# A change to a kernel

A Trainium2 kernel in raw Bass. Each change is traced through the code before it is run; then its result is given, and at the end why.

## The inputs

The reference program's inputs, by name, type and shape:

~~~text
x: float32 [10000, 128]
adj: float32 [10000, 10000]
L0_gnn_item_feat: float32 [10000, 128]
L0_gnn_W_item: float32 [128, 128]
L0_gnn_b_item: float32 [128]
L0_gnn_W_user: float32 [128, 128]
L0_gnn_b_user: float32 [128]
L1_gnn_W: float32 [128, 128]
L1_gnn_a: float32 [256, 1]
~~~

## The kernel

This version passes the check below. Parts that the changes do not touch are left out, as marked.

~~~python
from contextlib import ExitStack
import concourse.bass as bass
from concourse import mybir
ALU = mybir.AluOpType
ACT = mybir.ActivationFunctionType
F32 = mybir.dt.float32
U8 = mybir.dt.uint8
U32 = mybir.dt.uint32
AX_X = mybir.AxisListType.X
P = 128
D = 128
Q = 32
A = P // Q
IB = 512
TPB = IB // P
SB = 2 * IB
SPC = 8
LN_EPS = 1e-5
SLOPE = 0.2
F_CAP = 75.0
EMPTY = 1e-18
LOWEST = -3.0e38
def resnorm_two_graph_layers(nc, x, adj, item, w_item, b_item, w_user, b_user, w_att, a_att, out):
    N = x.shape[0]
    NB = N // IB
    TAIL = N - NB * IB
    TG = -(-TAIL // Q)
    TW = TG * Q
    STEPS = -(-N // P)
    WIN = STEPS * Q
    BASE = [0, WIN, 2 * WIN, N - WIN]
    DUP = 3 * WIN - BASE[3]
    NC = -(-STEPS // SPC)
    LS = STEPS - (NC - 1) * SPC
    NP = NB * IB + IB
    HC = NC // 2
    RAW = 5
    HG = IB // Q // 2
    PW = 2 * SPC * Q
    UPB = NC
    HALVES = 2 * NC
    NK = (NB + 1) // 2
    KW = IB + TAIL
    TZ = D + 2
    OD = D + 1
    SG = 4
    SGROUPS = -(-STEPS // SG)
    S1 = 64
    SPLIT = STEPS - 2 * SPC
    ITEM_GROUPS = [(0,), (1,), (2,)] + [(c, c + 1) for c in range(3, NC - 1, 2)] + [(NC - 1,)]
    WB = IB // 4
    assert NC % 2 == 0 and NB % 2 == 1 and UPB % RAW == 0 and 0 < DUP < P and TG > HG and NK == NC
    assert TAIL == 2 * P + 16 and S1 % SG == 0 and BASE[3] + S1 * Q <= NB * IB and BASE[3] + Q * Q <= (NB - 2) * IB
    def steps_of(c):
        return SPC if c < NC - 1 else LS
    with ExitStack() as ctx:
        def sb(name, shape, dt=F32):
            return ctx.enter_context(nc.sbuf_tensor(name, shape, dt))
        def sem(name):
            return ctx.enter_context(nc.semaphore(name))
        mask_dram = nc.dram_tensor("mask_scratch", [NB + 1, P, NC * WB], U32, kind="Internal").ap()
        x1_dram = nc.dram_tensor("x1_scratch", [NP, D], F32, kind="Internal").ap()
        t_dram = nc.dram_tensor("t_scratch", [1, NP], F32, kind="Internal").ap()
        s_dram = nc.dram_tensor("s_scratch", [1, NP], F32, kind="Internal").ap()
# ... lines 65 to 68 left out
        sums, quot, relu_p, exp_n, x1_in = (area_h[:, 2 * uw + i * SB:2 * uw + (i + 1) * SB] for i in range(5))
# ... lines 70 to 88 left out
        area_s = sb("area_s", [P, 4, IB])
        x_in = area_s[:, 0, :]
        x_t, yz = area_s[:, 1, :], area_s[:, 2, :]
        x1_rows = area_s[:, 3, :].rearrange("p (t d) -> p t d", d=D)
        o_out = area_s[:, 0:2, :].rearrange("p b (t d) -> p (b t) d", d=D)
# ... lines 94 to 97 left out
        ident = z_right[:, 0:P]
        ones = sb("ones", [P, P])
        drop_last = sb("drop_last", [P, P])
        w_in = sb("w_in", [P, 3, D])
        w_t = sb("w_t", [P, 3, D])
        a_cols = sb("a_cols", [P, 2])
# ... lines 104 to 111 left out
        empty_sums = sb("empty_sums", [P, 1])
        ts_col = sb("ts_col", [P, 2, TPB])
        ts_row = sb("ts_row", [2 * TPB, P])
        t_max = sb("t_max", [P, NB + 2])
        t_part = sb("t_part", [P, 1])
# ... lines 117 to 122 left out
        c_col = sb("c_col", [P, STEPS])
        den_inv = sb("den_inv", [P, 2 * TPB])
        stats = sb("stats", [P, 2 * TPB, 6])
        mv = sb("mv", [P, 2 * TPB, 2])
        std_o = sb("std_o", [P, 2 * TPB])
        rstd_o = sb("rstd_o", [P, 2 * TPB])
        mean_r = sb("mean_r", [P, 2 * TPB])
        banks = [ctx.enter_context(nc.psum_tensor(f"bank{i}", [P, IB], F32)) for i in range(8)]
        acc1 = banks[0:2]
        ps_z, ps_tst = banks[3:5], banks[5]
        item_banks = (banks[4:6], banks[2:4])
        h_banks = (banks[0:2], banks[6:8])
        ps_setup = banks[6:8]
        acc2 = (banks[0:2], banks[2:4])
        ps_out = banks[4:7]
        ps_top = banks[7]
        weights_loaded = sem("weights_loaded")
        constants_made = sem("constants_made")
        weights_turned = sem("weights_turned")
# ... lines 142 to 148 left out
        vectors_loaded = sem("vectors_loaded")
# ... lines 150 to 166 left out
        masks_stored = [sem("masks_stored0"), sem("masks_stored1")]
        x_loaded = sem("x_loaded")
        x_turned = sem("x_turned")
        relu_done = sem("relu_done")
        residual_added = sem("residual_added")
# ... lines 172 to 231 left out
        def blocks(eng, body):
            body(0, 0, IB, True)
            body(1, 1, IB, False)
            body(2, 0, IB, False)
            with eng.Fori(3, NB - 1, 2) as k:
                body(k, 1, IB, False)
                body(k + 1, 0, IB, False)
            body(NB, 1, TW, False)
        def super_blocks(eng, body):
            body(0, 0, SB, True)
            body(1, 1, SB, False)
            with eng.Fori(1, NK // 2 - 1) as half:
                body(2 * half, 0, SB, False)
                body(2 * half + 1, 1, SB, False)
            body(NK - 2, 0, SB, False)
            body(NK - 1, 1, KW, False)
        def is_first(k):
            return isinstance(k, int) and k == 0
        def tiles_of(width):
            return [(t, min(P, width - t * P)) for t in range(-(-width // P))]
        PARTS = [(0, IB // P), (IB // P, len(tiles_of(KW)))]
        def last_rows(n):
            return min(P, KW - n * P)
        def last_sums_at(t):
            return (ps_out[t // 2], (t % 2) * OD) if t < PARTS[0][1] else (ps_out[2], (t - PARTS[1][0]) * OD)
        def prob_of(k, b):
            late = isinstance(k, int) and k == NK - 1 and b >= SPLIT + SPC
            return prob_late[:, b - SPLIT - SPC, :] if late else prob[:, b % SPC, :]
        def load_adjacency(eng, k, u, width, quarters):
            pair, half, slot = u // 2, u % 2, u % RAW
            cols = PW if pair < HC - 1 else (SPC + LS) * Q
            if u >= RAW:
                v = u - RAW
                eng.wait_ge(half_turned, k * HALVES + 4 * (v // 2) + v % 2 + 3)
            elif not is_first(k):
                v = u + UPB - RAW
                eng.wait_ge(half_turned, (k - 1) * HALVES + 4 * (v // 2) + v % 2 + 3)
            for a in quarters:
                lo = BASE[a] + pair * PW
                if half == 0 or width == IB:
                    src = adj[bass.ds(k * IB + half * HG * Q, HG * Q), lo:lo + cols].rearrange("(g i) w -> i g w", i=Q)
                    dst = raw[a * Q:(a + 1) * Q, slot, :, 0:cols]
                else:
                    rows = TAIL - HG * Q
                    src = adj[N - rows:N, lo:lo + cols]
                    dst = raw[a * Q:a * Q + rows, slot, 0, 0:cols]
                eng.dma_start(dst, src).then_inc(adj_loaded[slot], 16)
        def load_items(eng, group, quarters):
            chunks = ITEM_GROUPS[group]
            n = steps_of(chunks[0])
            for a in quarters:
                lo = BASE[a] + chunks[0] * SPC * Q
                rows = item[lo:lo + len(chunks) * n * Q, :]
                home = h[a * Q:(a + 1) * Q, chunks[0] * SPC:chunks[0] * SPC + len(chunks) * n, :]
                if n == SPC:
                    rows = rows.rearrange("(c j s) d -> j c (s d)", c=len(chunks), j=Q)
                    home = home.rearrange("p (c s) d -> p c (s d)", c=len(chunks))
                else:
                    rows = rows.rearrange("(s j) d -> j s d", j=Q)
                eng.dma_start(home, rows).then_inc(item_loaded[group], 16)
        @block.sync
        def _(sp):
            sp.dma_start(w_in[:, 0, :], w_item).then_inc(w_item_loaded, 16)
            load_items(sp, 0, (0, 1))
            sp.dma_start(vectors[:, 0:D], b_item.rearrange("(a d) -> a d", a=1)).then_inc(vectors_loaded, 16)
            sp.dma_start(vectors[:, D:3 * D], a_att.rearrange("d a -> a d")).then_inc(vectors_loaded, 16)
            sp.dma_start(vectors[:, 3 * D:4 * D], b_user.rearrange("(a d) -> a d", a=1)).then_inc(vectors_loaded, 16)
            for group in range(1, len(ITEM_GROUPS)):
                load_items(sp, group, (0, 1))
            for u in range(RAW):
                load_adjacency(sp, 0, u, IB, (0, 1))
            for n, w in ((1, w_user), (2, w_att)):
                sp.dma_start(w_in[:, n, :], w).then_inc(weights_loaded, 16)
            sp.dma_start(x_in.rearrange("p (t d) -> p t d", d=D), x[0:IB, :].rearrange("(t p) d -> p t d", p=P)).then_inc(x_loaded, 16)
            def load_x(k, width):
                sp.wait_ge(x_turned, k)
                blocks_in = x_in.rearrange("p (b f) -> p b f", f=Q)
                for a in range(A):
                    cols = slice(a * Q, (a + 1) * Q)
                    if width == IB:
                        src = x[bass.ds(k * IB, IB), cols].rearrange("(b i) f -> i b f", i=Q)
                        sp.dma_start(blocks_in[a * Q:(a + 1) * Q, :, :], src).then_inc(x_loaded, 16)
                    else:
                        full = TAIL // Q
                        src = x[NB * IB:NB * IB + full * Q, cols].rearrange("(b i) f -> i b f", i=Q)
                        sp.dma_start(blocks_in[a * Q:(a + 1) * Q, 0:full, :], src).then_inc(x_loaded, 16)
                        rest = TAIL - full * Q
                        sp.dma_start(blocks_in[a * Q:a * Q + rest, full, :], x[N - rest:N, cols]).then_inc(x_loaded, 16)
            def block_loads(k, par, width, first):
                for u in range(UPB):
                    if first and u < RAW:
                        continue
                    if u == 0:
                        load_x(k, width)
                    load_adjacency(sp, k, u, width, (0, 1))
            blocks(sp, block_loads)
            def load_mask(k, par):
                for half in range(2):
                    src = mask_dram[bass.ds(2 * k + half, 1), :, :].rearrange("o p (c w) -> (o p) c w", w=WB)
                    sp.dma_start(packed_in[:, par, :, half * WB:(half + 1) * WB], src).then_inc(mask_loaded[par], 16)
            def load_x1(k):
                if not is_first(k):
                    sp.wait_ge(residual2_added, k)
                sp.dma_start(x1_in.rearrange("p (t d) -> p t d", d=D),
                             x1_dram[bass.ds(k * SB, SB), :].rearrange("(t p) d -> p t d", p=P)).then_inc(x1_loaded, 16)
            def load_t(part):
                for lo in ((0,) if part == 0 else (Q, 2 * Q)):
                    n = min(STEPS, lo + Q) - lo
                    for a in range(A):
                        src = t_dram[:, BASE[a] + lo * Q:BASE[a] + (lo + n) * Q].rearrange("o (s j) -> (o s) j", j=Q)
                        sp.dma_start(t_blocks[a * Q:a * Q + n, lo:lo + Q], src).then_inc(t_loaded[part], 16)
            def load_right(part):
                lo, hi = ((0, S1 // 2), (S1 // 2, S1), (S1, STEPS))[part]
                for a in range(A):
                    rows = x1_dram[BASE[a] + lo * Q:BASE[a] + hi * Q, :]
                    sp.dma_start(awh[a * Q:(a + 1) * Q, lo:hi, :], rows.rearrange("(s j) d -> j s d", j=Q)).then_inc(awh_loaded[part], 16)
            last = NB * HALVES
            sp.wait_ge(h_ready, NC)
# ... lines 350 to 367 left out
            sp.wait_ge(s_stored_dram, 16 * (NB + 1))
            sp.dma_start(f_row[:, SB:NP], s_dram[:, SB:NP].to_broadcast([P, NP - SB])).then_inc(s_loaded[1], 16)
            for half in range(2):
                sp.wait_ge(masks_stored[half], 16 * (NB + 1))
            def layer2(k, par, width, first):
                if not (isinstance(k, int) and k >= NK - 1):
                    if not (isinstance(k, int) and k >= NK - 2):
                        sp.wait_ge(mask_unpacked, (k + 1) * NC)
                        load_mask(k + 2, par)
                    load_x1(k + 1)
# ... lines 378 to 386 left out
        def _(pool):
            nc.gpsimd.memset(ones[:, :], 1.0).then_inc(constants_made, 1)
            nc.gpsimd.memset(ident, 0.0).then_inc(constants_made, 1)
            pool.wait_ge(constants_made, 2)
# ... lines 391 to 403 left out
                                    pattern=[[0, P]], channel_multiplier=1).then_inc(constants_made, 1)
            pool.wait_ge(constants_made, 6)
            nc.gpsimd.affine_select(out=drop_last[:, :], in_=drop_last[:, :], compare_op=ALU.not_equal, fill=0.0, base=2 - 2 * P,
                                    pattern=[[1, P]], channel_multiplier=1).then_inc(constants_made, 1)
            whole = DUP // Q
            pool.wait_ge(constants_made, 7)
            nc.gpsimd.memset(bit_inv[3 * Q:P, 0:whole], 0.0).then_inc(constants_made, 1)
            pool.wait_ge(constants_made, 8)
            nc.gpsimd.memset(bit_inv[3 * Q:3 * Q + DUP % Q, whole:whole + 1], 0.0).then_inc(constants_made, 1)
            pool.wait_ge(constants_made, 9)
            pool.wait_ge(h_ready, 1)
            nc.gpsimd.memset(h[3 * Q:P, 0:whole, :], 0.0).then_inc(h_cleared, 1)
            pool.wait_ge(h_cleared, 1)
            nc.gpsimd.memset(h[3 * Q:3 * Q + DUP % Q, whole:whole + 1, :], 0.0).then_inc(h_cleared, 1)
        @block.tensor
        def _(pe):
            def item_transposes(c):
                for group, chunks in enumerate(ITEM_GROUPS):
                    if c == chunks[0]:
                        pe.wait_ge(item_loaded[group], 16 * A)
                if c >= 2:
                    pe.wait_ge(item_turned_sb, c - 1)
                order = ident.rearrange("p (a g j) -> p g a j", a=A, j=Q // SPC) if steps_of(c) == SPC else ident
                for s in range(steps_of(c)):
                    to = item_banks[c % 2][s // 4][:, (s % 4) * P:(s % 4 + 1) * P]
                    mm = nc.tensor.transpose(to, h[:, c * SPC + s, :], order)
                mm.then_inc(item_turned, 1)
            def h_products(c):
                n = steps_of(c)
                pe.wait_ge(item_turned_sb, c + 1)
                if c >= 2:
                    pe.wait_ge(h_ready, c - 1)
                for s in range(n):
                    mm = nc.tensor.matmul(h_banks[c % 2][s // 4][:, (s % 4) * D:(s % 4 + 1) * D],
                                          item_t[:, c % 2, s * P:(s + 1) * P], w_t[:, 0, :], start=True, stop=True)
                mm.then_inc(h_product, 1)
            def keep_busy(bank, n):
                for _ in range(n):
                    nc.tensor.matmul(bank[:, 0:P], ones[:, :], ones[:, :], start=True, stop=True)
            pe.wait_ge(constants_made, 1)
            keep_busy(banks[1], 13)
            pe.wait_ge(constants_made, 3)
            pe.wait_ge(w_item_loaded, 16)
            nc.tensor.transpose(ps_setup[0][:, 0:D], w_in[:, 0, :], ident).then_inc(w_item_turned, 1)
            item_transposes(0)
            item_transposes(1)
            pe.wait_ge(vectors_loaded, 48)
            nc.tensor.matmul(ps_setup[1][:, 0:D], ones[0:1, :], vectors[0:1, 0:D], start=True, stop=True)
            for n, lo in enumerate((2 * D, D, 3 * D)):
                mm = nc.tensor.matmul(ps_setup[1][:, D + n:D + n + 1], vectors[0:1, lo:lo + D], ones[0:1, 0:1], start=True, stop=True)
            mm.then_inc(vectors_spread, 1)
            pe.wait_ge(w_item_turned_sb, 1)
            for c in range(NC):
                if 1 <= c < NC - 1:
                    item_transposes(c + 1)
                if c == 1:
                    pe.wait_ge(vectors_sb, 1)
                h_products(c)
            def weight_products(c):
                if c == 4:
                    pe.wait_ge(weights_loaded, 16 * 2)
                    for n in (1, 2):
                        mm = nc.tensor.transpose(banks[3 + n][:, 0:D], w_in[:, n, :], ident)
                    mm.then_inc(weights_turned, 1)
                if c == 5:
                    pe.wait_ge(x_loaded, 16)
                    for t in range(TPB):
                        mm = nc.tensor.transpose(banks[2][:, t * P:(t + 1) * P], x_in[:, t * D:(t + 1) * D], ident)
                    mm.then_inc(first_x_turned, 1)
                if c == 6:
                    pe.wait_ge(weights_turned_sb, 1)
                    nc.tensor.matmul(banks[3][:, 0:2], w_t[:, 2, :], a_cols[:, :], start=True, stop=True).then_inc(wa_product, 1)
                if c == 7:
                    pe.wait_ge(wa_sb, 1)
                    nc.tensor.matmul(ps_setup[0][:, 0:2], ones[:, :], w_ts[:, :], start=True, stop=True)
                    pe.wait_ge(constants_made, 7)
                    nc.tensor.matmul(ps_setup[1][:, 0:D], drop_last[:, :], w_in[:, 2, :], start=True, stop=True).then_inc(setup_products, 1)
            def z_rows(k, width):
                pe.wait_ge(residual_added, k + 1)
                if is_first(k):
                    pe.wait_ge(z_right_made, 1)
                else:
                    pe.wait_ge(x1_rows_ready, k)
                for t, m in tiles_of(width):
                    mm = nc.tensor.matmul(ps_z[t // 2][0:m, (t % 2) * TZ:(t % 2 + 1) * TZ], yz[:, t * P:t * P + m], z_right[:, :],
                                          start=True, stop=True)
                mm.then_inc(z_rows_ready, 1)
            def scores_back(k):
                pe.wait_ge(scores_made, k + 1)
                if not is_first(k):
                    pe.wait_ge(scores_sb, k)
                nc.tensor.transpose(ps_tst[0:2 * TPB, 0:P], ts_col[:, :, :].rearrange("p o t -> p (o t)"), ident).then_inc(scores_turned, 1)
            def contract(k, par, width, first):
                live = width if width == IB else TAIL
                for c in range(NC):
                    if first:
                        pe.wait_ge(h_ready, c + 1)
                        if c == 0:
                            pe.wait_ge(h_cleared, 2)
                    pe.wait_ge(half_turned, k * HALVES + 2 * c + 2)
                    if c == 0 and not (isinstance(k, int) and k < 2):
                        pe.wait_ge(relu_done, k - 1)
                    if c == (8 if first else 4):
                        pe.wait_ge(x_turned, k + 1)
                        if first:
                            pe.wait_ge(weights_turned_sb, 1)
                        nc.tensor.matmul(acc1[par][:, 0:live], w_t[:, 1, :], x_t[:, 0:live], start=False, stop=False)
                    for s in range(steps_of(c)):
                        mm = nc.tensor.matmul(acc1[par][:, 0:live], h[:, c * SPC + s, :],
                                              adj_t[:, c % 2, s * width:s * width + live],
                                              start=(c == 0 and s == 0), stop=(c == NC - 1 and s == LS - 1))
                    mm.then_inc(chunk_contracted, 1)
                    if first:
                        weight_products(c)
                    else:
                        if c == 2:
                            z_rows(k - 1, IB)
                        if c == 7:
                            scores_back(k - 1)
            blocks(pe, contract)
            z_rows(NB, TAIL)
            pe.wait_ge(top_partial, 1)
            nc.tensor.transpose(ps_top[0:1, 0:P], t_part[:, :], ident).then_inc(top_turned, 1)
            pe.wait_ge(top_found, 1)
            nc.tensor.matmul(ps_top[:, P:P + 1], ones[0:1, :], t_top[0:1, 0:1], start=True, stop=True).then_inc(top_broadcast, 1)
            scores_back(NB)
            def out_products(k, width):
                pe.wait_ge(sums_sb, 2 * (k + 1))
                if not is_first(k):
                    pe.wait_ge(exp_done, k)
                for t, m in tiles_of(width):
                    mm = nc.tensor.matmul(ps_out[t // 3][0:m, (t % 3) * OD:(t % 3 + 1) * OD], sums[:, t * P:t * P + m], w_fin[:, :],
                                          start=True, stop=True)
                mm.then_inc(out_product, 1)
            def layer2(k, par, width, first):
                if not (isinstance(k, int) and k < 2):
                    pe.wait_ge(sums_sb, 2 * (k - 1))
                for b in range(STEPS):
                    if first and b % SG == 0:
                        pe.wait_ge(right_ready, b // SG + 1)
                    pe.wait_ge(weights_made, k * STEPS + b + 1)
                    now = prob_of(k, b)
                    left = nc.tensor.matmul(acc2[par][0][:, 0:IB], awh[:, b, :], now[:, 0:IB], start=b == 0, stop=b == STEPS - 1)
                    if isinstance(k, int) and k == NK - 1 and b >= SPLIT:
                        if b == STEPS - 1:
                            left.then_inc(last_contracted, 1)
                        continue
                    nc.tensor.matmul(acc2[par][1][:, 0:width - IB], awh[:, b, :], now[:, IB:width],
                                     start=b == 0, stop=b == STEPS - 1).then_inc(step_contracted, 1)
                    if b == 6 and not first:
                        out_products(k - 1, SB)
                    if first and b == 40:
                        pe.wait_ge(x1_summed, NB + 1)
                        for t in range(TPB):
                            mm = nc.tensor.matmul(ps_top[:, 0:1], x1_acc[:, t * P:(t + 1) * P], ones[:, 0:1],
                                                  start=t == 0, stop=t == TPB - 1)
                        mm.then_inc(x1_sum_product, 1)
            super_blocks(pe, layer2)
            def last_products(part):
                pe.wait_ge(sums_sb, 2 * (NK - 1) + part + 1)
                for t in range(*PARTS[part]):
                    bank, at = last_sums_at(t)
                    mm = nc.tensor.matmul(bank[:, at:at + OD], sums[:, t * P:(t + 1) * P], w_fin[:, :], start=True, stop=True)
                mm.then_inc(last_product, 1)
            for b in range(SPLIT, STEPS):
                right = nc.tensor.matmul(acc2[1][1][:, 0:TAIL], awh[:, b, :], prob_of(NK - 1, b)[:, IB:KW], start=False, stop=b == STEPS - 1)
                if b == SPLIT + 2:
                    pe.wait_ge(exp_done, NK - 1)
                    last_products(0)
            right.then_inc(last_contracted, 1)
            last_products(1)
        @block.vector
        def _(dve):
            dve.wait_ge(w_item_turned, 1)
            nc.vector.tensor_copy(w_t[:, 0, :], ps_setup[0][:, 0:D]).then_inc(w_item_turned_sb, 1)
            dve.wait_ge(vectors_spread, 1)
            nc.vector.tensor_copy(a_cols[:, :], ps_setup[1][:, D:D + 2])
            nc.vector.tensor_copy(b_user_col[:, :], ps_setup[1][:, D + 2:D + 3])
            nc.vector.tensor_copy(b_item_row[:, :], ps_setup[1][:, 0:D]).then_inc(vectors_sb, 1)
            dve.wait_ge(vectors_sb, 1)
            def half_transposed(k, c, half, width):
                u = 2 * (c // 2) + half
                steps = steps_of(c)
                groups = HG if half == 0 or width == IB else TG - HG
                if c % 2 == 0:
                    dve.wait_ge(adj_loaded[u % RAW], (k * (UPB // RAW) + u // RAW + 1) * (16 * A))
                if half == 0 and not (is_first(k) and c < 2):
                    dve.wait_ge(chunk_contracted, k * NC + c - 1)
                    dve.wait_ge(mask_made, k * NC + c - 1)
                dst = adj_t[:, c % 2, 0:steps * width].rearrange("p (s g i) -> p s g i", s=steps, i=Q)[:, :, half * HG:half * HG + groups, :]
                src = raw[:, u % RAW, 0:groups, (c % 2) * SPC * Q:((c % 2) * SPC + steps) * Q].rearrange("p g (s i) -> p s g i", i=Q)
                nc.vector.transpose(dst, src).then_inc(half_turned, 1)
            def residual(k, width):
                dve.wait_ge(relu_done, k + 1)
                nc.vector.tensor_tensor(yz[:, 0:width], yz[:, 0:width], x_t[:, 0:width], ALU.add).then_inc(residual_added, 1)
            def x_transposed(k, width):
                if is_first(k):
                    dve.wait_ge(first_x_turned, 1)
                    nc.vector.tensor_copy(x_t, banks[2][:, :]).then_inc(x_turned, 1)
                    return
                dve.wait_ge(x_loaded, (1 if width == IB else 5) * 16 + 64 * k)
                dve.wait_ge(residual_added, k)
                nc.vector.transpose(x_t[:, 0:width], x_in[:, 0:width]).then_inc(x_turned, 1)
            def z_of(t):
                return ps_z[t // 2], (t % 2) * TZ
            def row_stats1(k, width):
                dve.wait_ge(z_rows_ready, k + 1)
                tiles = tiles_of(width)
                for t, m in tiles:
                    bank, at = z_of(t)
                    last = nc.vector.bn_stats(stats[0:m, t, :], bank[0:m, at:at + D])
                last.then_inc(norm1_stats, 1)
                dve.wait_ge(norm1_stats, k + 1)
                nc.vector.nop(nofuse=True)
                for t, m in tiles:
                    last = nc.vector.bn_aggr(mv[0:m, t, :], stats[0:m, t, :])
                last.then_inc(norm1_moments, 1)
            def scores(k, width):
                nt = len(tiles_of(width))
                dve.wait_ge(norm1_deviations, k + 1)
                nc.vector.reciprocal(rstd_o[:, 0:nt], std_o[:, 0:nt]).then_inc(norm1_reciprocals, 1)
                dve.wait_ge(norm1_reciprocals, k + 1)
                if not is_first(k):
                    dve.wait_ge(scores_turned, k)
                for q in range(-(-nt // 2)):
                    m = min(2, nt - 2 * q)
                    last = nc.vector.tensor_tensor(ts_col[:, :, 2 * q:2 * q + m].rearrange("p o t -> p t o"),
                                                   ps_z[q][:, 0:m * TZ].rearrange("p (t d) -> p t d", d=TZ)[:, :, D:TZ],
                                                   rstd_o[:, 2 * q:2 * q + m, None].to_broadcast([P, m, 2]), ALU.mult)
                last.then_inc(scores_made, 1)
                dve.wait_ge(scores_made, k + 1)
                if width == IB:
                    nc.vector.reduce_max(t_max[:, bass.ds(k, 1)], ts_col[:, 0, :], AX_X).then_inc(t_max_taken, 1)
                else:
                    nc.vector.reduce_max(t_max[:, NB:NB + 1], ts_col[:, 0, 0:2], AX_X)
                    nc.vector.tensor_copy(t_max[0:TAIL - 2 * P, NB + 1:NB + 2], ts_col[0:TAIL - 2 * P, 0, 2:3]).then_inc(t_max_taken, 1)
            def normed(k, width):
                if not is_first(k):
                    dve.wait_ge(x1_stored_dram, 16 * k)
                    dve.wait_ge(x1_summed, k)
                for t, m in tiles_of(width):
                    bank, at = z_of(t)
                    last = nc.vector.tensor_scalar(x1_rows[0:m, t, :], bank[0:m, at:at + D], mv[0:m, t, 0:1],
                                                   rstd_o[0:m, t:t + 1], ALU.subtract, ALU.mult)
                last.then_inc(x1_rows_ready, 1)
            def summed(k, width):
                dve.wait_ge(x1_rows_ready, k + 1)
                if width == IB:
                    nc.vector.tensor_tensor(x1_acc[:, :], x1_acc[:, :], x1_rows.rearrange("p t d -> p (t d)"), ALU.add).then_inc(x1_summed, 1)
                else:
                    dve.wait_ge(x1_summed, k)
                    nc.vector.tensor_tensor(x1_acc[:, 0:2 * D], x1_acc[:, 0:2 * D], x1_rows[:, 0:2, :].rearrange("p t d -> p (t d)"), ALU.add)
                    live = TAIL - 2 * P
                    nc.vector.tensor_tensor(x1_acc[0:live, 2 * D:3 * D], x1_acc[0:live, 2 * D:3 * D], x1_rows[0:live, 2, :], ALU.add).then_inc(x1_summed, 1)
            packs = packing[:, :].rearrange("p (s w) -> p s w", w=WB)
            def pack1(k, c, width):
                dve.wait_ge(mask_made, k * NC + c + 1)
                w = width // 4
                m = mask_out[:, c % 2, 0:SPC * width].bitcast(U32).rearrange("p (s w) -> p s w", s=SPC)
                nc.vector.scalar_tensor_tensor(out=packs[:, 0:4, 0:w], in0=m[:, 0:4, :], scalar=4, in1=m[:, 4:8, :],
                                               op0=ALU.logical_shift_left, op1=ALU.bitwise_or).then_inc(packed_to_4, 1)
            def pack2(k, c, width):
                dve.wait_ge(packed_to_4, k * NC + c + 1)
                w = width // 4
                nc.vector.scalar_tensor_tensor(out=packs[:, 4:6, 0:w], in0=packs[:, 0:2, 0:w], scalar=2, in1=packs[:, 2:4, 0:w],
                                               op0=ALU.logical_shift_left, op1=ALU.bitwise_or).then_inc(packed_to_2, 1)
            def pack3(k, c, width):
                dve.wait_ge(packed_to_2, k * NC + c + 1)
                if c % HC == 0 and not is_first(k):
                    dve.wait_ge(masks_stored[c // HC], 16 * k)
                w = width // 4
                at = (c % HC) * WB
                nc.vector.scalar_tensor_tensor(out=packed[:, c // HC, at:at + w], in0=packs[:, 4, 0:w], scalar=1,
                                               in1=packs[:, 5, 0:w], op0=ALU.logical_shift_left, op1=ALU.bitwise_or).then_inc(packed_to_1, 1)
            for c in range(NC):
# ... lines 679 to 684 left out
                for q in range(-(-n // 4)):
                    m = min(4, n - 4 * q)
                    last = nc.vector.tensor_tensor(h[:, c * SPC + 4 * q:c * SPC + 4 * q + m, :],
                                                   h_banks[c % 2][q][:, 0:m * D].rearrange("p (s d) -> p s d", d=D),
                                                   b_item_row[:, None, :].to_broadcast([P, m, D]), ALU.add)
                last.then_inc(h_ready, 1)
            def transposes(k, par, width, first):
                for c in range(NC):
# ... lines 693 to 704 left out
                    if first and c == 5:
                        dve.wait_ge(weights_turned, 1)
                        for n in (1, 2):
                            last = nc.vector.tensor_copy(w_t[:, n, :], banks[3 + n][:, 0:D])
                        last.then_inc(weights_turned_sb, 1)
                    if first and c == 7:
                        dve.wait_ge(wa_product, 1)
                        nc.vector.tensor_copy(w_ts[:, :], banks[3][:, 0:2]).then_inc(wa_sb, 1)
                    if first and c == 9:
                        dve.wait_ge(setup_products, 1)
# ... lines 715 to 730 left out
            blocks(dve, transposes)
            def unpack(k, par, width, c, steps=None):
                w = width // 4
                lo, hi = steps or (0, steps_of(c))
# ... lines 735 to 739 left out
                if not (is_first(k) and c < 2):
                    dve.wait_ge(weights_made, k * STEPS + ((c - 1) * SPC if c > 0 else -LS))
                done = nc.vector.tensor_tensor(unpacked[:, c % 2, lo:hi, 0:w], packed_in[:, par, c, None, 0:w].to_broadcast([P, n, w]),
                                               bit_of[:, lo:hi, None].to_broadcast([P, n, w]), ALU.bitwise_and)
                if hi == steps_of(c):
                    done.then_inc(mask_unpacked, 1)
# ... lines 746 to 757 left out
            nc.vector.tensor_scalar(shift[:, 2:3], top, -1.0, F_CAP / (1.0 - SLOPE), ALU.mult, ALU.add)
            nc.vector.tensor_scalar(shift[:, 0:1], top, -1.0, None, ALU.mult)
            nc.vector.tensor_scalar(shift[:, 1:2], top, 1.0 - SLOPE, None, ALU.mult).then_inc(shifts_made, 1)
            def capped(k):
                dve.wait_ge(s_loaded[0 if is_first(k) else 1], 16)
                mine = f_row[:, 0:SB] if is_first(k) else f_row[:, bass.ds(k * SB, SB)]
                nc.vector.tensor_scalar(mine, mine, shift[:, 2:3], None, ALU.min).then_inc(s_capped, 1)
            def ab_columns(part):
                lo, hi = (0, Q) if part == 0 else (Q, STEPS)
                dve.wait_ge(columns_made, part + 1)
                nc.vector.tensor_tensor(ab_col[:, lo:hi], a_col[:, lo:hi], bit_inv[:, lo:hi], ALU.mult).then_inc(ab_made, 1)
# ... lines 769 to 773 left out
            def empty_rows():
                dve.wait_ge(x1_sum_product, 1)
                nc.vector.tensor_scalar(not_last[:, :], ident[:, P - 1:P], -1.0, 1.0, ALU.mult, ALU.add).then_inc(empty_steps, 1)
                dve.wait_ge(empty_steps, 1)
                nc.vector.scalar_tensor_tensor(out=empty_part[:, :], in0=ps_top[:, 0:1], scalar=EMPTY / N, in1=not_last[:, :],
                                               op0=ALU.mult, op1=ALU.mult).then_inc(empty_steps, 1)
                dve.wait_ge(empty_steps, 2)
                nc.vector.scalar_tensor_tensor(out=empty_sums[:, :], in0=ident[:, P - 1:P], scalar=EMPTY, in1=empty_part[:, :],
                                               op0=ALU.mult, op1=ALU.add).then_inc(empty_made, 1)
            def denominators(bank, n):
                return bank[:, 0:n * OD].rearrange("p (t d) -> p t d", d=OD)[:, :, D:OD]
            def reciprocals_of(k, width):
                nt = len(tiles_of(width))
                dve.wait_ge(out_product, k + 1)
                for q in range(-(-nt // 3)):
                    m = min(3, nt - 3 * q)
                    last = nc.vector.reciprocal(den_inv[:, 3 * q:3 * q + m, None], denominators(ps_out[q], m))
                last.then_inc(reciprocals, 1)
            def row_stats2(k, width):
# ... lines 793 to 800 left out
                dve.wait_ge(residual2_added, k + 1)
                nc.vector.nop(nofuse=True)
                for t, m in tiles_of(width):
                    last = nc.vector.bn_stats(stats[0:m, t, :], quot[0:m, t * D:(t + 1) * D])
                last.then_inc(norm2_stats, 1)
                dve.wait_ge(norm2_stats, k + 1)
                nc.vector.nop(nofuse=True)
                for t, m in tiles_of(width):
                    last = nc.vector.bn_aggr(mv[0:m, t, :], stats[0:m, t, :])
                last.then_inc(norm2_moments, 1)
            def scales2(k, width):
                nt = len(tiles_of(width))
                dve.wait_ge(norm2_deviations, k + 1)
                nc.vector.reciprocal(rstd_o[:, 0:nt], std_o[:, 0:nt]).then_inc(norm2_steps, 1)
                dve.wait_ge(norm2_steps, 2 * k + 1)
                nc.vector.scalar_tensor_tensor(out=mean_r[:, 0:nt], in0=mv[:, 0:nt, 0:1].rearrange("p t o -> p (t o)"), scalar=-1.0,
                                               in1=rstd_o[:, 0:nt], op0=ALU.mult, op1=ALU.mult).then_inc(norm2_steps, 1)
# ... lines 818 to 867 left out
            def last_part(part):
                lo, hi = PARTS[part]
                n, mine, order = hi - lo, slice(lo * D, hi * D), range(lo, hi)
                per_bank = 2 if part == 0 else n
                dve.wait_ge(last_product, part + 1)
                for t in range(lo, hi, per_bank):
                    done = nc.vector.reciprocal(den_inv[:, t:t + per_bank, None], denominators(last_sums_at(t)[0], per_bank))
                done.then_inc(last_reciprocal, 1)
                dve.wait_ge(last_reciprocal, part + 1)
                nc.vector.nop(nofuse=True)
                for t in range(lo, hi, per_bank):
                    sums_in = last_sums_at(t)[0][:, 0:per_bank * OD].rearrange("p (t d) -> p t d", d=OD)[:, :, 0:D]
                    done = nc.vector.tensor_tensor(relu_p[:, t * D:(t + per_bank) * D].rearrange("p (t d) -> p t d", d=D), sums_in,
                                                   den_inv[:, t:t + per_bank, None].to_broadcast([P, per_bank, D]), ALU.mult)
                done.then_inc(last_quotient, 1)
                dve.wait_ge(last_quotient, part + 1)
# ... lines 884 to 891 left out
                dve.wait_ge(last_residual, part + 1)
                nc.vector.nop(nofuse=True)
                for t in order:
                    m = last_rows(t)
                    done = nc.vector.bn_stats(stats[0:m, t, :], quot[0:m, t * D:(t + 1) * D])
                done.then_inc(last_stats, 1)
                dve.wait_ge(last_stats, part + 1)
                nc.vector.nop(nofuse=True)
                for t in order:
                    m = last_rows(t)
                    done = nc.vector.bn_aggr(mv[0:m, t, :], stats[0:m, t, :])
                done.then_inc(norm2_moments, 1)
                dve.wait_ge(norm2_deviations, NK + part)
                nc.vector.reciprocal(rstd_o[:, lo:hi], std_o[:, lo:hi]).then_inc(norm2_steps, 1)
                dve.wait_ge(norm2_steps, 2 * (NK - 1 + part) + 1)
                nc.vector.scalar_tensor_tensor(out=mean_r[:, lo:hi], in0=mv[:, lo:hi, 0:1].rearrange("p t o -> p (t o)"), scalar=-1.0,
                                               in1=rstd_o[:, lo:hi], op0=ALU.mult, op1=ALU.mult).then_inc(norm2_steps, 1)
                dve.wait_ge(norm2_steps, 2 * (NK - 1 + part) + 2)
                dve.wait_ge(rows_stored, 32 * (NK - 1))
                nc.vector.nop(nofuse=True)
                for t in order if part == 0 else (lo, lo + 2):
                    m = last_rows(t)
                    done = nc.vector.tensor_scalar(o_out[0:m, t, :], quot[0:m, t * D:(t + 1) * D], rstd_o[0:m, t:t + 1], mean_r[0:m, t:t + 1],
                                                   ALU.mult, ALU.add)
                    if part == 1 or t == hi - 1:
                        done.then_inc(last_rows_dve, 1)
            last_part(0)
            last_part(1)
        @block.scalar
        def _(act):
            load_items(act, 0, (2, 3))
            act.wait_ge(constants_made, 1)
            nc.scalar.copy(table_warm[:, 0:1], ones[:, 0:1])
            for group in range(1, len(ITEM_GROUPS)):
                load_items(act, group, (2, 3))
            for c in range(NC):
                act.wait_ge(item_turned, c + 1)
                if c in (2, 4, 6):
                    load_adjacency(act, 0, (c - 2) // 2, IB, (2, 3))
                if c >= 2:
                    act.wait_ge(h_product, c - 1)
                n = steps_of(c)
                turned = item_t[:, c % 2, 0:n * P].rearrange("p (q s) -> p s q" if n == SPC else "p (s q) -> p s q", s=n)
                for q in range(-(-n // 4)):
                    m = min(4, n - 4 * q)
                    last = nc.scalar.copy(turned[:, 4 * q:4 * q + m, :], item_banks[c % 2][q][:, 0:m * P].rearrange("p (s q) -> p s q", s=m))
                last.then_inc(item_turned_sb, 1)
            for u in range(3, RAW):
                load_adjacency(act, 0, u, IB, (2, 3))
            def mask_chunk(k, c, width):
                act.wait_ge(half_turned, k * HALVES + 2 * c + 2)
                if not (is_first(k) and c < 2):
                    act.wait_ge(packed_to_4, k * NC + c - 1)
                w = steps_of(c) * width
                nc.scalar.activation(mask_out[:, c % 2, 0:w], adj_t[:, c % 2, 0:w], ACT.Sign).then_inc(mask_made, 1)
            def store_masks(k, half):
                act.wait_ge(packed_to_1, k * NC + (half + 1) * HC)
                act.dma_start(mask_dram[bass.ds(k, 1), :, half * HC * WB:(half + 1) * HC * WB].rearrange("o p w -> (o p) w"),
                              packed[:, half, :]).then_inc(masks_stored[half], 16)
            def loads_ahead(k, c, nxt):
                for u in (c + RAW - 1, c + RAW):
                    if u < UPB:
                        load_adjacency(act, k, u, IB if nxt else TW, (2, 3))
                    elif nxt:
                        load_adjacency(act, k + 1, u - UPB, nxt, (2, 3))
            def relu(k, par, width):
                act.wait_ge(chunk_contracted, NC * (k + 1))
                if not is_first(k):
                    act.wait_ge(z_rows_ready, k)
                nc.scalar.activation(yz[:, 0:width], acc1[par][:, 0:width], ACT.Relu, bias=b_user_col[:, 0:1]).then_inc(relu_done, 1)
            def deviations(k, width):
                nt = len(tiles_of(width))
                act.wait_ge(norm1_moments, k + 1)
                if not is_first(k):
                    act.wait_ge(norm1_reciprocals, k)
                nc.scalar.activation(std_o[:, 0:nt], mv[:, 0:nt, 1:2].rearrange("p t o -> p (t o)"), ACT.Sqrt,
                                     bias=eps_col[:, 0:1]).then_inc(norm1_deviations, 1)
            def x1_stored(k):
                act.wait_ge(x1_rows_ready, k + 1)
                act.dma_start(x1_dram[bass.ds(k * IB, IB), :].rearrange("(t p) d -> p t d", p=P), x1_rows).then_inc(x1_stored_dram, 16)
            def scores_out(k):
                act.wait_ge(scores_turned, k + 1)
                if not is_first(k):
                    act.wait_ge(t_stored_dram, 16 * k)
                    act.wait_ge(s_stored_dram, 16 * k)
                nc.scalar.copy(ts_row[:, :], ps_tst[0:2 * TPB, 0:P]).then_inc(scores_sb, 1)
                act.wait_ge(scores_sb, k + 1)
                act.dma_start(t_dram[:, bass.ds(k * IB, IB)].rearrange("o (t p) -> (o t) p", p=P), ts_row[0:TPB, :]).then_inc(t_stored_dram, 16)
                act.dma_start(s_dram[:, bass.ds(k * IB, IB)].rearrange("o (t p) -> (o t) p", p=P), ts_row[TPB:2 * TPB, :]).then_inc(s_stored_dram, 16)
            def layer1(k, par, width, first, nxt=IB):
                for c in range(NC):
# ... lines 983 to 998 left out
                    if isinstance(k, int) and k == NB and c == 7:
                        act.wait_ge(half_turned, k * HALVES + 2 * 8)
                        act.wait_ge(s_stored_dram, 16 * (NB - 2))
                        act.dma_start(f_row[:, 0:SB], s_dram[:, 0:SB].to_broadcast([P, SB])).then_inc(s_loaded[0], 16)
            layer1(0, 0, IB, True)
            layer1(1, 1, IB, False)
            layer1(2, 0, IB, False)
# ... lines 1006 to 1014 left out
            def columns(part):
                lo, hi = (0, Q) if part == 0 else (Q, STEPS)
                act.wait_ge(t_cols_made, part + 1)
                t = t_cols[:, lo:hi]
                nc.scalar.activation(a_col[:, lo:hi], t, ACT.Exp, bias=shift[:, 0:1])
                nc.scalar.activation(c_col[:, lo:hi], t, ACT.Exp, bias=shift[:, 1:2], scale=-(1.0 - SLOPE)).then_inc(columns_made, 1)
            def f_part(k):
                act.wait_ge(s_capped, k + 1)
                mine = f_row[:, 0:SB] if is_first(k) else f_row[:, bass.ds(k * SB, SB)]
                nc.scalar.activation(mine, mine, ACT.Exp, bias=shift[:, 1:2], scale=1.0 - SLOPE).then_inc(f_ready, 1)
            def right_factors(lo, hi):
                for g in range(lo // SG, -(-hi // SG)):
                    n = min(hi, (g + 1) * SG)
                    for b in range(g * SG, n):
                        nc.scalar.activation(awh[:, b, 0:D - 1], awh[:, b, 0:D - 1], ACT.Copy, scale=ab_col[:, b:b + 1])
                    nc.scalar.copy(awh[:, g * SG:n, D - 1:D], ab_col[:, g * SG:n, None]).then_inc(right_ready, 1)
            act.wait_ge(shifts_made, 1)
            columns(0)
# ... lines 1033 to 1046 left out
            def layer2(k, par, width, first):
# ... lines 1048 to 1062 left out
                for t, m in tiles_of(width):
                    mine, sums_in = slice(t * D, (t + 1) * D), ps_out[t // 3][0:m, (t % 3) * OD:(t % 3) * OD + D]
                    nc.scalar.activation(relu_p[0:m, mine], sums_in, ACT.Relu, scale=den_inv[0:m, t:t + 1])
                for t, m in tiles_of(width):
                    mine, sums_in = slice(t * D, (t + 1) * D), ps_out[t // 3][0:m, (t % 3) * OD:(t % 3) * OD + D]
                    last = nc.scalar.activation(exp_n[0:m, mine], sums_in, ACT.Exp, scale=den_inv[0:m, t:t + 1])
                last.then_inc(exp_done, 1)
# ... lines 1070 to 1081 left out
                act.wait_ge(rows_ready, k + 1)
                rows = out[bass.ds(k * SB, SB), :].rearrange("(t p) d -> p t d", p=P)
                for t in (0, TPB):
                    act.dma_start(rows[:, t:t + TPB, :], o_out[:, t:t + TPB, :]).then_inc(rows_stored, 16)
                if not (isinstance(k, int) and k >= NK - 2):
                    f_part(k + 2)
# ... lines 1088 to 1090 left out
            def last_part(part):
                lo, hi = PARTS[part]
                mine, width = slice(lo * D, hi * D), IB if part == 0 else TAIL
                nc.scalar.activation(table_warm[:, 1:2], eps_col[:, :], ACT.Exp)
                act.wait_ge(last_contracted, part + 1)
# ... lines 1096 to 1117 left out
_INS = ['x', 'adj', 'L0_gnn_item_feat', 'L0_gnn_W_item', 'L0_gnn_b_item', 'L0_gnn_W_user', 'L0_gnn_b_user', 'L1_gnn_W', 'L1_gnn_a']
def kernel(**inputs):
# ... lines 1120 to 1125 left out
    for name in _INS:
        a = _np.ascontiguousarray(inputs[name])
        arrays[f"in_{name}_dram"] = a
        args.append(nc.dram_tensor(f"in_{name}_dram", a.shape, _mybir.dt.from_np(a.dtype), kind="ExternalInput").ap())
    out = nc.dram_tensor("out_0_dram", inputs['x'].shape, _mybir.dt.float32, kind="ExternalOutput").ap()
# ... lines 1131 to 1134 left out
~~~

## The check

Each version is built for the chip and then run in the instruction-level simulator with its race detector on. The run must end, and the outputs must be finite and agree with the reference within bounds. A version can fail by a data race, a semaphore race, a deadlock, NaN or inf, wrong values, a read of memory that it has not written, or a refusal by the build. The simulator fills memory that was never written with NaN and refuses most reads of bytes that still belong to an earlier tile.

## Change 1, to the kernel above

~~~diff
--- before.py
+++ after.py
@@ -300,9 +300,8 @@
                 load_items(sp, group, (0, 1))
             for u in range(RAW):
                 load_adjacency(sp, 0, u, IB, (0, 1))
-            for n, w in ((1, w_user), (2, w_att)):
-                sp.dma_start(w_in[:, n, :], w).then_inc(weights_loaded, 16)
-            sp.dma_start(x_in.rearrange("p (t d) -> p t d", d=D), x[0:IB, :].rearrange("(t p) d -> p t d", p=P)).then_inc(x_loaded, 16)
+            sp.dma_start(w_in[:, 1, :], w_user).then_inc(weights_loaded, 16)
+            sp.dma_start(x_in, x[0:IB, :].rearrange("(p t) d -> p (t d)", t=TPB)).then_inc(x_loaded, 16)
             def load_x(k, width):
                 sp.wait_ge(x_turned, k)
                 blocks_in = x_in.rearrange("p (b f) -> p b f", f=Q)
@@ -441,7 +440,11 @@
                 for _ in range(n):
                     nc.tensor.matmul(bank[:, 0:P], ones[:, :], ones[:, :], start=True, stop=True)
             pe.wait_ge(constants_made, 1)
-            keep_busy(banks[1], 13)
+            for a in range(A):
+                rows = slice(a * Q, (a + 1) * Q)
+                nc.tensor.matmul((banks[0], banks[1], banks[3], banks[6])[a][:, 0:2 * P], ones[rows, :],
+                                 ones[rows, None, :].to_broadcast([Q, 2, P]), start=True, stop=True, tile_position=(a * Q, 0))
+            keep_busy(banks[1], 6)
             pe.wait_ge(constants_made, 3)
             pe.wait_ge(w_item_loaded, 16)
             nc.tensor.transpose(ps_setup[0][:, 0:D], w_in[:, 0, :], ident).then_inc(w_item_turned, 1)
@@ -521,12 +524,15 @@
                         if c == 7:
                             scores_back(k - 1)
             blocks(pe, contract)
+            keep_busy(ps_out[2], 4)
             z_rows(NB, TAIL)
+            keep_busy(ps_out[2], 10)
             pe.wait_ge(top_partial, 1)
             nc.tensor.transpose(ps_top[0:1, 0:P], t_part[:, :], ident).then_inc(top_turned, 1)
             pe.wait_ge(top_found, 1)
             nc.tensor.matmul(ps_top[:, P:P + 1], ones[0:1, :], t_top[0:1, 0:1], start=True, stop=True).then_inc(top_broadcast, 1)
             scores_back(NB)
+            keep_busy(ps_out[2], 15)
             def out_products(k, width):
                 pe.wait_ge(sums_sb, 2 * (k + 1))
                 if not is_first(k):
@@ -599,7 +605,8 @@
             def x_transposed(k, width):
                 if is_first(k):
                     dve.wait_ge(first_x_turned, 1)
-                    nc.vector.tensor_copy(x_t, banks[2][:, :]).then_inc(x_turned, 1)
+                    nc.vector.tensor_copy(x_t.rearrange("p (i t) -> p i t", t=TPB),
+                                      banks[2][:, :].rearrange("p (t i) -> p i t", t=TPB)).then_inc(x_turned, 1)
                     return
                 dve.wait_ge(x_loaded, (1 if width == IB else 5) * 16 + 64 * k)
                 dve.wait_ge(residual_added, k)
@@ -938,6 +945,7 @@
                 last.then_inc(item_turned_sb, 1)
             for u in range(3, RAW):
                 load_adjacency(act, 0, u, IB, (2, 3))
+            act.dma_start(w_in[:, 2, :], w_att).then_inc(weights_loaded, 16)
             def mask_chunk(k, c, width):
                 act.wait_ge(half_turned, k * HALVES + 2 * c + 2)
                 if not (is_first(k) and c < 2):
~~~

### Trace

1. Hunks in order.
 - SP prologue: `w_in[:, 2, :]` is no longer loaded here. `w_in[:, 1, :]` still increments `weights_loaded`. The first x load now uses `"(p t) d -> p (t d)"` with t=4 into `x_in`, on `x_loaded`.
 - PE prologue: 13 warm-up matmuls into bank 1 become four K=32 matmuls at `tile_position=(a * Q, 0)` into banks 0, 1, 3, 6 (columns 0:256), then 6 full matmuls into bank 1.
 - PE between layers: `keep_busy(ps_out[2], n)` with n = 4, 10, 15. `ps_out = banks[4:7]`, so this is bank 6, columns 0:128.
 - DVE `x_transposed`, first block: the copy of bank 2 into `x_t` is permuted.
 - ACT: `w_in[:, 2, :]` is loaded after the prologue adjacency loads, incrementing `weights_loaded`.

2. x layout. With `(p t)`, t=4, partition p slot t holds row 4p+t: partition 0 holds rows 0..3, partition 127 holds rows 508..511. Both sides are [128, 512], and each source row is 2048 contiguous bytes. Does PE still read it as four 128-column slices? `banks[2][:, t * P:(t + 1) * P]` is the transpose of `x_in[:, t * D:(t + 1) * D]`, so bank 2 column t*128+i holds x row 4i+t.

3. Permuted copy. The source view `"p (t i) -> p i t"` with t=4 gives i=128, and element (i, t) is column t*128+i, which is row 4i+t. The destination `"p (i t) -> p i t"` puts (i, t) at column 4i+t. For (0,3): bank column 384, row 3, goes to column 3. For (64,1): bank column 192, row 257, goes to 257. For (127,3): column 511 goes to 511. So `x_t` column n is row n again, as `residual` and the `w_t[:, 1, :]` matmul need. Both shapes are [128,128,4] fp32; VectorE reads one PSUM tensor whose partition comes from dim 0, and all 512 columns stay within one 2 KiB bank. The stride costs time only.

4. Do later x blocks depend on the first layout? `load_x(1, ...)` rewrites `x_in` in 32x32 blocks after `sp.wait_ge(x_turned, k)` with k=1. That increment comes from the permuted copy, which itself waited on `first_x_turned`, set by the last of the PE reads of `x_in`. The x increments remain 16 in the prologue and 64 per later full block, so the DVE threshold 16+64k at k=1 is 80, unchanged.

5. `weights_loaded` with two issuers. SP adds 16 and ACT adds 16, and the only printed wait is `pe.wait_ge(weights_loaded, 16 * 2)`. Could 32 arrive with one load partial? The total ever added is 32, so the value 32 requires every engine part of both DMAs. No intermediate threshold is used, and that settles the count.

6. Can the moved load starve PE? PE waits at `c == 4` of `contract(0)`. ACT reaches the load after its item loop (waits on `item_turned` and `h_product`) and `load_adjacency(act, 0, u, ...)` for u=3,4, which take neither wait branch, since u < RAW and k is 0. PE issues all item transposes and h products before `blocks(pe, contract)`. No arrow runs back from c=4 to ACT's load. Readers of `w_in[:, 2, :]` are the transpose at c=4 and the `drop_last` product at c=7, both behind the wait of 32. No printed line writes `w_in[:, 2, :]` otherwise.

7. Are the four row-tiled matmuls legal? For a=0..3, rows are 0:32, 32:64, 64:96, 96:128. Stationary is [32,128], moving is [32,2,128] with a zero step, output is [128,256]: K=32 and M=128, 1024 bytes in one bank. The tile row matches the operands' start partition (0/32/64/96) and the column tile is 0, where the output starts. That is the match the Trainium skill's TensorE page demands. Multi-dimensional moving against a flat output already occurs with `order` in `item_transposes`. The skill does not say that fp32 is barred from row tiling, which leaves a small builder doubt. `ones` is written by the first Pool memset, before `constants_made` reaches 1.

8. Do row tiles share a bank? The Trainium skill's PSUM page warns that TensorE writes from different row tiles into one bank × quadrant collide. The four outputs go to banks 0, 1, 3 and 6, all distinct. The sharper question is tile row 32 into bank 1 followed by `keep_busy(banks[1], 6)`. The full matmul occupies all four row groups, including the one still used by a=1, so it is not a disjoint row tile running beside it. It also comes after a=3, and the TensorE page states that matmuls start and complete in program order. The hazard described is between row tiles of one tiling mode. Not a demonstrated conflict, though a strict checker could look here.

9. Later users of banks 0, 3 and 6. Bank 6 is next written by the w_item transpose, after the six full matmuls and two semaphore waits. Bank 3 is next written by `item_transposes(1)`, and bank 0 by `h_products(0)`. All are TensorE writes in program order. DVE's first bank 6 read follows `w_item_turned`, incremented by that transpose. Each later group begins with `start=True`, so the bits left by the warm-up are cleared or overwritten.

10. Inter-layer warm-ups in bank 6. Which engine might read bank 6 then? Its h products were read by DVE before `h_ready`, and `contract(0)` waits up to `h_ready` NC. `ps_setup[0][:, 0:2]` is consumed after `setup_products` at DVE c=9 of the first block; the consuming lines are left out. If they sit there on DVE, they precede all block 1 transposes on the DVE queue, and PE waits for those `half_turned` values long before block NB ends. At the tail, relu reads `acc1` (banks 0 and 1), z statistics and rows read banks 3 and 4, the score transpose uses bank 5, and top uses bank 7. None is bank 6.

11. Do the warm-ups break an open accumulation group? At `keep_busy(ps_out[2], 4)`, block NB's accumulation group has ended, and it lived in bank 1. After z_rows the matmuls are single groups. The next bank 6 use is `out_products(0)`, t=6 and 7, `start=True`, on the same engine; its readers wait on `out_product`. Clearing bits in bank 6 disturbs nobody.

12. Waiting order. The added PE matmuls carry no waits or increments, so they add no cycle and change no count. `keep_busy` is defined in the same PE function, and `ones` has its own SBUF tensor with no later printed writer.

13. Weighing. The permutation composes to identity, both weight loads are fully awaited, and bank 6 has no visible concurrent reader. The riskiest new access is the row-tiled write to bank 1 followed by the full-array write there; program-order completion on TensorE and the shared row group close it. Residual doubt is builder acceptance of fp32 row tiling and the omitted consumer of `ps_setup[0]`. The forecast is a pass.

Verdict before the run: it passes the check (chance of passing: 85 in 100).

### Result

The version passed the check. It also gave the right result on a Trainium2 chip.

## Why change 1 passed

A near version failed with a data race:

~~~text
PsumBankConflict: PSUM bank conflict (core 0): PE WRITE(bank7) and the earlier PE WRITE(bank7) both use PSUM bank 7, partitions 0-31, and nothing orders them: the earlier instruction is PE instruction #4 and engine PE is only synchronized with PE instructions through #0. PSUM collision: two Tensor Engine matmuls from different row tiles (stationary operands at SBUF partitions 96 and 0, tiling mode 32x128) write the same PSUM bank quadrant (partitions 0-127 and 0-127) without ordering. The PE array runs different row tiles of one tiling mode concurrently; on trn2 this is NRT error 1004 (PSUM_COLLISION) at 4 or more fp32 columns per matmul and silently wrong sums at 1-2 columns.
[cut]
~~~

From that version to this one:

~~~diff
--- before.py
+++ after.py
@@ -443,5 +443,5 @@
             for a in range(A):
                 rows = slice(a * Q, (a + 1) * Q)
-                nc.tensor.matmul((banks[0], banks[1], banks[6], banks[7])[a][:, 0:2 * P], ones[rows, :],
+                nc.tensor.matmul((banks[0], banks[1], banks[3], banks[6])[a][:, 0:2 * P], ones[rows, :],
                                  ones[rows, None, :].to_broadcast([Q, 2, P]), start=True, stop=True, tile_position=(a * Q, 0))
             keep_busy(banks[1], 6)
~~~

The most fragile place is the set of four K=32 warm-up matmuls. Each uses another row tile, and no PE completion is awaited before the setup products.

The deciding rule is in the message and on the PSUM page of the Trainium skill: different row tiles of one tiling mode must not write one bank × quadrant unordered.

The K=1 product `nc.tensor.matmul(ps_setup[1][:, 0:D], ones[0:1, :], vectors[0:1, 0:D], ...)` starts at partition 0 and writes all 128 partitions of bank 7. In the near version the tuple `(banks[0], banks[1], banks[6], banks[7])` gave bank 7 to a=3, at partitions 96:128. The message names row tiles 96 and 0 in mode 32x128 on bank 7. The later partner is likely this K=1 product. The waits on `constants_made`, `w_item_loaded`, `vectors_loaded` and the first `item_loaded` groups follow no PE work.

The line `(banks[0], banks[1], banks[3], banks[6])[a]` keeps bank 7 free. Banks 1, 3 and 6 are next written by K=128 operations: `keep_busy`, `item_transposes(1)` and the `w_in[:, 0, :]` transpose. Bank 0 was written by row tile 0. Later K=1 products go to bank 7 only.

The trace in hindsight. The forecast was right. Steps 7 to 9 decided it, with steps 2 and 3 clearing the permuted x layout. 

Step 9 has a gap. It rests on "All are TensorE writes in program order", yet the near version's two writes were also in program order and were reported. What clears banks 1, 3 and 6 is that their later writers use the full array. The K=1 products into `ps_setup[1]`, row tile 0 in bank 7, were never weighed.

The pass settles the doubts of step 7 (fp32 row tiling) and step 8 (a full matmul after row tile 32 in bank 1). Step 10 rested on left-out lines for the reader of `ps_setup[0]`; the run reported no conflict there.

To carry over. When matmuls with K of 32 or less are added at several row tiles, list every other small-K matmul, K=1 broadcasts included, with its row tile and bank. Check that no two different row tiles of one tiling mode write one bank quadrant without an explicit drain or a wait on the earlier one's completion; issue order on TensorE does not count as one.
